# A change to a kernel

A Trainium2 kernel in raw Bass. Each change is traced through the code before it is run; then its result is given, and at the end why.

## The inputs

From the reference program:

~~~python
kernel_name = 'mk_adaln_d2_jaxref_r8_e86b7f'
~~~

The reference program's inputs, by name, type and shape:

~~~text
L0_attn_x: float32 [8, 1024, 128]
L0_attn_Wq: float32 [512, 128]
L0_attn_Wk: float32 [512, 128]
L0_attn_Wv: float32 [1024, 128]
L0_ffn_w_q: float32 [128, 2048]
L0_ffn_bn_gamma: float32 [2048]
L0_ffn_bn_beta: float32 [2048]
L0_ffn_keys: float32 [8, 32, 2, 128]
L0_ffn_down_embed: float32 [1024, 128]
L0_ffn_up_embed: float32 [1024, 128]
L0_c: float32 [8, 128]
L0_wmod: float32 [128, 768]
L1_attn_W_qkva: float32 [384, 128]
L1_attn_gamma: float32 [128]
L1_ffn_W_r: float32 [128, 128]
L1_ffn_W_k: float32 [128, 128]
L1_ffn_W_v: float32 [128, 128]
L1_ffn_mu_r: float32 [128]
L1_ffn_mu_k: float32 [128]
L1_c: float32 [8, 128]
L1_wmod: float32 [128, 768]
~~~

## The kernel

This version passes the check below. Parts that the changes do not touch are left out, as marked.

~~~python
from contextlib import ExitStack
import concourse.bass as bass
from concourse import mybir
P = 128
B, N, D = 8, 1024, 128
TB = N // P
TT = B * TB
H, R = 8, 64
G = 16
NK, TOPK = 32, 8
LAG, DEEP = 5, 8
ROW_STEPS = (4, 5, 6, 7, 8, 9, 11, 12)
OUT_0, OUT_1, WEIGHTS, MAXIMA = 2, 9, 13, 14
LOW_LAG = 2
LN_EPS, BN_EPS, NORM_EPS = 1e-5, 1e-5, 1e-12
HALF = N // 2
# ... lines 17 to 42 left out
def build_attention(nc, x_dram, cT, wmod, w_qk, wv, xt, last_gate, ones, ident, ident_dram, half_neg, bank2, ring, obank, x_scratch, spare, wmod_sb, tile_sum, scales, table_loads):
    with ExitStack() as ctx:
        def sb(name, shape, dt=F32):
            return ctx.enter_context(nc.sbuf_tensor(name, shape, dt))
        def sem(name):
            return ctx.enter_context(nc.semaphore(name))
# ... lines 49 to 65 left out
        mean_var = sb("mean_var", [P, TB, 2])
        var = sb("var", [P, TB])
        rstd = sb("rstd", [P, TB])
# ... lines 69 to 227 left out
        def _(pool):
# ... lines 229 to 239 left out
            def root(n):
                pool.wait_ge(var_ready, n)
                nc.gpsimd.tensor_tensor(rstd[:], var[:], half_neg[:, 0:TB], ALU.pow).then_inc(rstd_ready, 1)
            def half_root(half):
                pool.wait_ge(var_ready, 2 * B + half)
                four = slice(4 * half, 4 * half + 4)
                nc.gpsimd.tensor_tensor(rstd[:, four], var[:, four], half_neg[:, 0:4], ALU.pow).then_inc(rstd_ready, 1)
# ... lines 247 to 300 left out
        def _(act):
            def wait_full(b, at):
                act.wait_ge(ring_full[bank_of(at)], filled(at))
            def turned_h(b, ahead):
                for k in range(2):
                    at = located(b, "t", ahead, k)
                    wait_full(b, at)
                    nc.scalar.activation(hT_f[:, k * HALF:(k + 1) * HALF], ring[bank_of(at)][:], ACT.Identity,
                                         bias=first_cols[:, 0, b + ahead:b + ahead + 1], scale=first_cols[:, 1, b + ahead:b + ahead + 1]).then_inc(hT_f_ready, 1)
            def q_and_k(b, h):
# ... lines 311 to 313 left out
                for k in range(2):
# ... lines 315 to 317 left out
                    bank = ring[bank_of(at)]
                    nc.scalar.activation(q_hh[s][0:R, cols], bank[0:R, :], ACT.Copy).then_inc(hi_ready, 1)
                    nc.scalar.activation(k_hl[s][0:R, cols], bank[R:P, :], ACT.Copy).then_inc(hi_ready, 1)
                    nc.scalar.activation(q_hh[s][R:P, cols], bank[0:R, :], ACT.Copy).then_inc(hi_ready, 1)
            def output_weights(b, h):
# ... lines 323 to 326 left out
                nc.scalar.activation(w_out[h % 2][:, 0:D], ring[bank_of(at)][:, 0:D], ACT.Copy).then_inc(w_ready, 1)
            def sums_out(b, h, half):
# ... lines 329 to 332 left out
                nc.scalar.activation(sums[half][:], obank[half][:], ACT.Copy).then_inc(sum_read, 1)
            def negated_max(b, h):
                for k in range(2):
                    at = located(b, "r", h, k)
                    wait_full(b, at)
                    nc.scalar.activation(q_lm[h % 2][R:R + 1, k * HALF:(k + 1) * HALF], ring[bank_of(at)][0:1, :], ACT.Copy, scale=-1.0).then_inc(neg_ready, 1)
# ... lines 339 to 366 left out
            nc.scalar.activation(silu[:, 0], c_sb[:], ACT.Exp, scale=-1.0).then_inc(exp_done, 1)
# ... lines 368 to 378 left out
        def _(dve):
            nc.vector.memset(half_neg[:], -0.5).then_inc(consts, 1)
# ... lines 381 to 390 left out
            def variance(link):
# ... lines 392 to 394 left out
                nc.vector.tensor_scalar(var[:], mean_var[:, :, 1], LN_EPS, None, ALU.add).then_inc(var_ready, 1)
# ... lines 396 to 440 left out
            def last_moments(link, half):
# ... lines 442 to 448 left out
                nc.vector.tensor_scalar(var[:, four], mean_var[:, four, 1], LN_EPS, None, ALU.add).then_inc(var_ready, 1)
# ... lines 450 to 488 left out
            def q_and_k(b, h):
# ... lines 490 to 492 left out
                for k in range(2):
                    cols = slice(k * HALF, (k + 1) * HALF)
                    bank = ring[bank_of(located(b, "p", h, k))]
                    dve.wait_ge(hi_ready, 6 * g + 3 * k + 3)
                    nc.vector.tensor_tensor(q_lm[s][0:R, cols], bank[0:R, :], q_hh[s][0:R, cols].bitcast(F32), ALU.subtract).then_inc(lo_ready, 1)
                    nc.vector.tensor_tensor(k_hl[s][R:P, cols], bank[R:P, :], k_hl[s][0:R, cols].bitcast(F32), ALU.subtract).then_inc(lo_ready, 1)
# ... lines 499 to 506 left out
            def row_maxima(b, h, i):
                if i == 0 and b * H + h:
                    dve.wait_ge(max_ready, b * H + h)
                for k in range(2):
                    at = located(b, "a", h, i, k)
                    wait_full(b, at)
                    nc.vector.tensor_reduce(maxes[:, i, k:k + 1], ring[bank_of(at)][:], AX.X, ALU.max).then_inc(rows_maxed, 1)
# ... lines 514 to 519 left out
            def gather_output(link, b, h, half):
                g, at = b * H + h, located(b, "o", h, half)
                one, t0 = ring[bank_of(at)], 4 * half
                three = obank[half][:, 0:3 * (D + 1)].rearrange("p (j d) -> p j d", j=3)
# ... lines 524 to 527 left out
                link(nc.vector.reciprocal(recip[:, t0 + 3:t0 + 4], one[:, D:D + 1]))
                if g:
                    dve.wait_ge(ring_o_read, 2 * (g - 1) + half + 2)
                add(t0 + 3, one[:, 0:D]).then_inc(ring_o_read, 1)
                dve.wait_ge(o_full, 2 * g + half + 1)
                link(nc.vector.reciprocal(recip[:, t0:t0 + 3], three[:, :, D]))
                if g:
                    dve.wait_ge(o_read, 6 * (g - 1) + 3 * half + 4)
                for j in range(3):
                    add(t0 + j, three[:, j, 0:D]).then_inc(o_read, 1)
# ... lines 538 to 605 left out
        def _(pe):
            def take(b, at):
# ... lines 608 to 610 left out
                return ring[bank_of(at)]
            def give(at, instruction):
                instruction.then_inc(ring_full[bank_of(at)], 1)
            def turn_h(b, ahead):
                for k in range(2):
                    pe.wait_ge(normed_ready, 2 * (b + ahead) + k + 1)
                    at = located(b, "t", ahead, k)
                    bank = take(b, at)
                    for i in range(4):
                        mm = nc.tensor.transpose(bank[:, i * P:(i + 1) * P], x1_next[:, 4 * k + i, :], ident[:])
                    give(at, mm)
            def q_and_k(b, h, batch):
                pe.wait_ge(hT_l_ready, 2 * batch + 2)
                for k in range(2):
                    at = located(b, "p", h, k)
                    bank, cols = take(b, at), slice(k * HALF, (k + 1) * HALF)
                    nc.tensor.matmul(bank[:], w_qk_l[:, h % H, :], hT_h[:, cols], start=True, stop=False)
                    nc.tensor.matmul(bank[:], w_qk_h[:, h % H, :], hT_l[:, cols], start=False, stop=False)
                    give(at, nc.tensor.matmul(bank[:], w_qk_h[:, h % H, :], hT_h[:, cols], start=False, stop=True))
            def weights_of(b, h):
                at = located(b, "w", h)
                bank = take(b, at)
# ... lines 633 to 635 left out
                give(at, nc.tensor.matmul(bank[:, 0:D], turn_now[:], wv_gated[:, h % H, :], start=True, stop=True))
            def score_rows(b, h, i):
# ... lines 638 to 640 left out
                for k in range(2):
                    at = located(b, "a", h, i, k)
                    bank = take(b, at)
                    give(at, nc.tensor.matmul(bank[:], q_hh[s][:, i * P:(i + 1) * P], k_hl[s][:, k * HALF:(k + 1) * HALF], start=True, stop=True))
            def turn_max(b, h):
                pe.wait_ge(max_ready, b * H + h + 1)
                for k in range(2):
                    at = located(b, "r", h, k)
                    bank = take(b, at)
                    for i in range(4):
                        mm = nc.tensor.matmul(bank[0:1, i * P:(i + 1) * P], row_max[:, 4 * k + i:4 * k + i + 1], ident_r[:], start=True, stop=True)
                    give(at, mm)
            def scores(b, h, s):
# ... lines 654 to 659 left out
                keys, queries = slice(i * P, (i + 1) * P), slice(half * HALF, (half + 1) * HALF)
                nc.tensor.matmul(st[s % 4], k_hl[w][:, keys], q_hh[w][:, queries], start=True, stop=False)
                nc.tensor.matmul(st[s % 4], k_h1[w][:, keys], q_lm[w][:, queries], start=False, stop=True).then_inc(st_full[s % 4], 1)
            def product(b, h, s):
# ... lines 664 to 670 left out
                nc.tensor.matmul(obank[half][:], x1_l[:, i, :], high, start=(i == 0), stop=False)
                nc.tensor.matmul(obank[half][:], x1_h[:, i, :], low, start=False, stop=False)
                nc.tensor.matmul(obank[half][:], x1_h[:, i, :], high, start=False, stop=(i == TB - 1)).then_inc(product_done, 1)
            def outputs(b, h, half):
                g = b * H + h
                at = located(b, "o", h, half)
                bank = take(b, at)
                pe.wait_ge(sum_read, 2 * g + half + 1)
                pe.wait_ge(w_ready, g + 2)
                for j in (3, 0, 1, 2):
                    out = bank[:, 0:D + 1] if j == 3 else obank[half][:, j * (D + 1):(j + 1) * (D + 1)]
# ... lines 682 to 705 left out
            def modulation():
# ... lines 707 to 711 left out
                for k in range(2):
                    mm = nc.tensor.matmul(bank2[0][0:B, k * HALF:k * HALF + 3 * D], silu[:, 1], wmod_sb[:, k * 3 * D:(k + 1) * 3 * D], start=True, stop=True)
# ... lines 714 to 732 left out
            nc.tensor.matmul(bank2[0][:, HALF:N], ones[:], bias_of.rearrange("p g k -> p (g k)"), start=True, stop=True)
# ... lines 734 to 740 left out
def build_product_key_table(nc, a, h2, ones, half_neg, banks, bank2, w_eff, sim_bias, three_ones, neg_mean, tile_sum, spare, wmod_sb, scales,
# ... lines 742 to 744 left out
    with ExitStack() as ctx:
        def sb(name, shape, dt=F32):
            return ctx.enter_context(nc.sbuf_tensor(name, shape, dt))
        def sem(name):
            return ctx.enter_context(nc.semaphore(name))
# ... lines 750 to 757 left out
        var = sb("pk_var", [P, 4, G])
# ... lines 759 to 775 left out
        bias, gram = bank2[0][:, 512:512 + G * NK], bank2[1][:, 0:D]
# ... lines 777 to 784 left out
        def _(act):
            nc.scalar.activation(bias_sb[:], bias[0:96], ACT.Copy).then_inc(bias_out, 1)
            nc.scalar.activation(sim_bias[:], bias[0:96], ACT.Copy).then_inc(bias_out, 1)
            act.wait_ge(sum_done, 2)
            nc.scalar.activation(neg_mean[:], banks[1][:, 0:1], ACT.Copy, scale=-1.0 / ntok).then_inc(mean_ready, 1)
# ... lines 790 to 796 left out
        def _(pool):
# ... lines 798 to 812 left out
            for k in range(2):
                groups = slice(HG * k, HG * k + HG)
                pool.wait_ge(var_ready, k + 1)
                nc.gpsimd.tensor_tensor(var[:, 2, groups], var[:, 1, groups], half_neg[:, 0:HG], ALU.pow).then_inc(rstd_ready, 1)
        @block.vector
        def _(dve):
# ... lines 819 to 826 left out
            for k in range(4):
                groups = slice(4 * k, 4 * k + 4)
# ... lines 829 to 831 left out
                link(nc.vector.tensor_reduce(var[:, 0, groups], prod[:], AX.X, ALU.add))
                if k % 2:
                    two = slice(4 * k - 4, 4 * k + 4)
                    nc.vector.tensor_scalar(var[:, 1, two], var[:, 0, two], BN_EPS, None, ALU.add).then_inc(var_ready, 1)
            for k in range(2):
                groups = slice(HG * k, HG * k + HG)
                dve.wait_ge(rstd_ready, k + 1)
                link(nc.vector.tensor_tensor(var[:, 3, groups], var[:, 2, groups], scales[:, 0, groups], ALU.mult))
                nc.vector.tensor_tensor(keys_s[:, groups], keysT[:, groups], spread(var[:, 3, groups], 2, NK), ALU.mult).then_inc(keys_ready, 1)
            for k in range(2):
                cols = slice(HG * NK * k, HG * NK * k + HG * NK)
# ... lines 843 to 868 left out
SHARE = 32
CODES = 3 * SHARE + 1
OWN = 64
# ... lines 872 to 877 left out
def build_experts(nc, x2, x_scratch, hc, ident, ones, banks, wide, w_eff, sim_bias, three_ones, neg_mean, low_iota, high_iota, early_iota, late_iota, downT, up, hot_rule, gate0, half_neg, later_loads, lead):
    with ExitStack() as ctx:
        def sb(name, shape, dt=F32):
            return ctx.enter_context(nc.sbuf_tensor(name, shape, dt))
        def sem(name):
            return ctx.enter_context(nc.semaphore(name))
# ... lines 884 to 911 left out
        c1, c1_dram, wmod1, wmod1_dram, mod_cols, shift_rows, scale_rows, spare_a, spare_b = lead
# ... lines 913 to 954 left out
        shares_ready = sem("ex_shares")
# ... lines 956 to 975 left out
        def _(sp):
            sp.dma_start(c1[:], c1_dram).then_inc(mod_in, 16)
            sp.dma_start(wmod1[:], wmod1_dram).then_inc(mod_in, 16)
            sp.dma_start(x2[:], x_scratch).then_inc(x_back, 16)
# ... lines 980 to 983 left out
        def _(act):
            def centred(u):
                act.wait_ge(turned_h, u + 1)
                nc.scalar.activation(hcT[:], h_bank[:, 0:2 * P], ACT.Identity, bias=neg_mean[:]).then_inc(hcT_ready, 1)
# ... lines 988 to 996 left out
            def float_ids(u):
# ... lines 998 to 1000 left out
                for dst, s, scale in ((x_part, 0, float(NK)), (y_part, 1, 1.0)):
                    nc.scalar.activation(dst[:], top_i[:, s].rearrange("p g k -> p k g"), ACT.Copy, scale=scale).then_inc(id_parts, 1)
# ... lines 1003 to 1005 left out
            def split_ids(u):
# ... lines 1007 to 1010 left out
                nc.scalar.activation(low_less[:], chosen_u[:, 1, :], ACT.Copy, bias=-127.0).then_inc(cast_done, 1)
            def coarse_shares(u):
                act.wait_ge(shares_ready, u + 1)
                nc.scalar.activation(to_turn[:, 2, :], shares[:], ACT.Copy, scale=W_SCALE).then_inc(coarse_share, 1)
# ... lines 1015 to 1020 left out
            def activations(u, k):
                act.wait_ge(g_full, 2 * u + k + 1)
                nc.scalar.activation(act_g[:, 4 * k:4 * k + 4, :], wide[k][:].rearrange("p (e t) -> p e t", e=4),
                                     ACT.Gelu_apprx_tanh).then_inc(g_ready, 1)
            def lows(u, begin, end):
                for j in range(begin, end):
# ... lines 1027 to 1030 left out
                    nc.scalar.activation(low_hot[:, first:first + 4, :], sim_bank[j % 2][:].rearrange("p (t m) -> p t m", t=4), ACT.Relu).then_inc(lows_read, 1)
# ... lines 1032 to 1039 left out
            def back(u):
                act.wait_ge(out_full, u + 1)
                nc.scalar.activation(x2[:, bass.ds(2 * u, 2), :], turn_bank[:, 0:256].rearrange("p (q d) -> p q d", q=2), ACT.Copy).then_inc(out_read, 1)
            def modulation_rows():
                for n in range(2):
                    act.wait_ge(mod_full, n + 1)
                    both = wide[n][:].rearrange("p (b j d) -> p b j d", b=4, j=2)
                    nc.scalar.activation(shift_rows[:, 4 * n:4 * n + 4, :], both[:, :, 0, :], ACT.Copy).then_inc(mod_read, 1)
                    nc.scalar.activation(scale_rows[:, 4 * n:4 * n + 4, :], both[:, :, 1, :], ACT.Copy, bias=ROOT_D, scale=ROOT_D).then_inc(mod_read, 1)
                act.wait_ge(mod_full, 3)
                nc.scalar.activation(mod_cols[:].rearrange("p j b -> p (j b)"), turn_bank[:, 0:4 * B], ACT.Copy).then_inc(mod_read, 1)
# ... lines 1051 to 1056 left out
            def means(u):
                act.wait_ge(out_read, u + 2)
                nc.scalar.sem_inc(turns, 1)
                for q in range(2):
                    row = x2[:, bass.ds(2 * u + q, 1), :].rearrange("p o d -> p (o d)")
                    last = nc.scalar.activation(scratch[:, 2 + q], row, ACT.Copy, scale=-1.0 / D, accum_out=neg_mu[:, q:q + 1])
                last.then_inc(neg_mu_ready, 1)
            def unit_rows(u):
                act.wait_ge(roots_ready, u + 2)
                nc.scalar.sem_inc(turns, 1)
                for q in range(2):
                    row = hc[:, bass.ds(2 * u + q, 1), :].rearrange("p o d -> p (o d)")
                    nc.scalar.activation(row, row, ACT.Copy, scale=roots[:, 2 + q:3 + q])
            def square_sums(u):
                act.wait_ge(neg_mu_ready, u + 1)
                nc.scalar.sem_inc(turns, 1)
                for q in range(2):
                    row = x2[:, bass.ds(2 * u + q, 1), :].rearrange("p o d -> p (o d)")
                    last = nc.scalar.activation(scratch[:, 4 + q], row, ACT.Square, bias=neg_mu[:, q:q + 1], accum_out=powers[:, q:q + 1])
                last.then_inc(powers_ready, 1)
            def unit_of(u):
# ... lines 1078 to 1094 left out
                back(u)
# ... lines 1096 to 1101 left out
            nc.scalar.activation(silu[:, 0], c1[:], ACT.Exp, scale=-1.0).then_inc(silu_steps, 1)
# ... lines 1103 to 1125 left out
            back(PAIRS - 2)
            lows(PAIRS - 1, SUMS_AT, BLOCKS)
            back(PAIRS - 1)
        @block.vector
        def _(dve):
            def front(u, base):
# ... lines 1132 to 1178 left out
                nc.vector.tensor_tensor(shares[:].rearrange("p (q k h) -> p q h k", q=2, k=TOPK), expd[:].rearrange("p (q h) k -> p q h k", q=2),
                                        spread(tot[:, 1, :].rearrange("p (q h) -> p q h", q=2), 3, TOPK), ALU.mult).then_inc(shares_ready, 1)
# ... lines 1181 to 1204 left out
            def weigh(u):
                dve.wait_ge(g_ready, 2 * u + 2)
                for k in range(2):
                    tok = slice(64 * k, 64 * k + 64)
                    dve.wait_ge(w_full, 4 * u + 2 * k + 2)
                    for q in range(2):
                        w = wide[q][:, 512 * k:512 * k + 512].rearrange("p (t e) -> p e t", e=8)
# ... lines 1212 to 1230 left out
        def _(pe):
# ... lines 1232 to 1245 left out
            def low_square(u, j):
# ... lines 1247 to 1251 left out
                elif not (isinstance(u, int) and u == 0):
# ... lines 1253 to 1257 left out
            def activations(u):
# ... lines 1259 to 1261 left out
                for e in range(8):
                    mm = nc.tensor.matmul(wide[e // 4][:, e % 4 * 2 * P:(e % 4 + 1) * 2 * P], downT[:, e * P:(e + 1) * P], hT[:], start=True, stop=True)
# ... lines 1264 to 1269 left out
            def modulation():
                pe.wait_ge(silu_steps, 5)
                for b in range(B):
                    mm = nc.tensor.matmul(wide[b // 4][:, b % 4 * 2 * D:(b % 4 + 1) * 2 * D], silu_rows[:, b], wmod1[:, 0:2 * D], start=True, stop=True)
# ... lines 1274 to 1278 left out
            def turn(u):
                pe.wait_ge(weights_ready, u + 1)
                pe.wait_ge(cast_done, 2 * u + 1)
                if not (isinstance(u, int) and u == 0):
                    pe.wait_ge(out_read, u)
                if isinstance(u, int) and u == 0:
                    pe.wait_ge(ident_ready, 1)
                for s in range(4):
                    mm = nc.tensor.matmul(turn_bank[:, s * P:(s + 1) * P], to_turn[:, s, :], ident_h[:], start=True, stop=True)
                mm.then_inc(turned, 1)
            def expert_weights(u):
                pe.wait_ge(hots_ready, 2 * u + 2)
                pe.wait_ge(g_ready, 2 * u + 2)
                for t in range(P):
# ... lines 1293 to 1296 left out
                    for part in range(2):
                        for q in range(2):
                            rows = slice(64 * q, 64 * q + 64)
                            mm = nc.tensor.matmul(wide[q][:, 8 * t:8 * t + 8], low_hot[rows, t, :], value_hot[rows, t, part, :],
# ... lines 1301 to 1303 left out
            def combine(u):
# ... lines 1305 to 1311 left out
                for q in range(2):
                    nc.tensor.matmul(turn_bank[:, q * D:(q + 1) * D], ident[:], x2[:, 2 * u + q, :], start=True, stop=False)
# ... lines 1314 to 1325 left out
            turn(0)
# ... lines 1327 to 1330 left out
            with pe.Fori(0, PAIRS - 2) as u:
# ... lines 1332 to 1335 left out
                turn(u + 1)
# ... lines 1337 to 1340 left out
            turn(PAIRS - 1)
# ... lines 1342 to 1346 left out
        def _(pool):
# ... lines 1348 to 1380 left out
            def rows_of_codes(u):
                pool.wait_ge(cast_done, 2 * u + 2)
                for part in range(PARTS):
# ... lines 1384 to 1386 left out
                    some = slice(OWN + SHARE * part, OWN + SHARE * part + SHARE)
                    nc.gpsimd.tensor_tensor(codes[0:SHARE, part, :], to_turn[some, 0, :], low_less[some, :], ALU.mult).then_inc(code_ready, 1)
                    pool.wait_ge(code_ready, 2 * PARTS * u + 2 * part + 1)
                    nc.gpsimd.sem_inc(turns, 1)
                    nc.gpsimd.tensor_copy(codes[SHARE:2 * SHARE, part, :], to_turn[some, 0, :]).then_inc(code_ready, 1)
                    pool.wait_ge(code_ready, 2 * PARTS * u + 2 * part + 2)
            def second_roots(n):
# ... lines 1394 to 1399 left out
                nc.gpsimd.tensor_tensor(roots[:], floored[:], half_neg[:, 0:4], ALU.pow).then_inc(roots_ready, 1)
            def modulated(u, b):
                pool.wait_ge(roots_ready, u + 1)
                nc.gpsimd.sem_inc(turns, 1)
                nc.gpsimd.tensor_tensor(scratch[:, 6:8], x2[:, bass.ds(2 * u, 2), :], spread(neg_mu[:], 2, D), ALU.add).then_inc(scaled_ready, 1)
# ... lines 1405 to 1407 left out
                scale, shift = [spread(t[:, bass.ds(b, 1), :].rearrange("p o d -> p (o d)"), 1, 2) for t in (scale_rows, shift_rows)]
                pool.wait_ge(scaled_ready, 3 * u + 2)
                nc.gpsimd.sem_inc(turns, 1)
                nc.gpsimd.tensor_tensor(scratch[:, 6:8], scratch[:, 6:8], scale, ALU.mult).then_inc(scaled_ready, 1)
# ... lines 1412 to 1416 left out
            nc.gpsimd.memset(floors[:, 0:2], D * LN_EPS).then_inc(codes_made, 1)
# ... lines 1418 to 1430 left out
            def batch_of_units(b):
                for i in range(4):
# ... lines 1433 to 1441 left out
                    elif not (isinstance(b, int) and i == 0):
# ... lines 1443 to 1462 left out
def build_second_layer(nc, x2, units, w_qkva, w_rkv, cols, mod_cols, shift_rows, scale_rows, ident, half_neg, ring, obank, wide, out):
    with ExitStack() as ctx:
        def sb(name, shape, dt=F32):
            return ctx.enter_context(nc.sbuf_tensor(name, shape, dt))
        def sem(name):
            return ctx.enter_context(nc.semaphore(name))
# ... lines 1469 to 1471 left out
        now_cols = sb("l1_now_cols", [P, 2, 2, B])
        prev_cols = sb("l1_prev_cols", [P, 2, 2, B])
        moments = sb("l1_moments", [P, 2, TB, 6])
        mean_var = sb("l1_mean_var", [P, 2, TB, 2])
        var = sb("l1_var", [P, 2, TB])
        rstd = sb("l1_rstd", [P, 2, TB])
# ... lines 1478 to 1482 left out
        mixed = sb("l1_mixed", [P, TB, D])
# ... lines 1484 to 1487 left out
        mix_now = sb("mix_now", [P, 2, N])
        mix_prev = sb("mix_prev", [P, 2, N + 1])
        rgate = sb("rgate", [P, N])
        kact = sb("kact", [P, N])
# ... lines 1492 to 1500 left out
        y_ready = sem("l1_y")
        y_back = sem("l1_y_back")
        x_scanned = sem("l1_x_scanned")
        var2_ready = sem("l1_var2")
        rstd2_ready = sem("l1_rstd2")
        mixed_ready = sem("l1_mixed_ready")
        mix_turned = sem("l1_mix_turned")
        shares_ready = sem("l1_mix_shares")
        xk_ready = sem("l1_xk")
        xr_ready = sem("l1_xr")
        k_full = sem("l1_k_full")
        r_full = sem("l1_r_full")
        relu_ready = sem("l1_relu")
        rgate_ready = sem("l1_rgate")
        kact_ready = sem("l1_kact")
        v_full = sem("l1_v_full")
        rv_ready = sem("l1_rv")
        rv_back = sem("l1_rv_back")
        x_ready = sem("l1_x")
        stored = sem("stored")
        block = ctx.enter_context(nc.Block())
        def half(k):
            return slice(k * HALF, (k + 1) * HALF)
        def some(b, k):
            return slice(b * TB + 4 * k, b * TB + 4 * k + 4)
        gate_a, mix_shift, mix_scale, gate_b = range(4)
        of_r, of_k, of_v = range(3)
        def gate(j, b):
            return mod_cols[:, j, b:b + 1]
        @block.sync
        def _(sp):
            for b in range(B):
                for k in range(2):
                    sp.wait_ge(x_ready, 2 * b + k + 1)
                    sp.dma_start(out[:, some(b, k), :], x2[:, some(b, k), :]).then_inc(stored, 16)
            sp.wait_ge(stored, 32 * B)
# ... lines 1537 to 1557 stand in the diff
        def _(act):
            def last_normed(k):
                act.wait_ge(last_steps, 3)
                for t in range(4 * k, 4 * k + 4):
                    made = nc.scalar.activation(h[:, t], x2[:, (B - 1) * TB + t], ACT.Identity, bias=shift[:, t:t + 1], scale=rstd[:, 0, t:t + 1])
                made.then_inc(last_steps, 1)
            def last_squares(k):
                act.wait_ge(last_steps, 7)
                for t in range(4 * k, 4 * k + 4):
                    made = nc.scalar.activation(units[:, (B - 1) * TB + t], h[:, t], ACT.Square, accum_out=squares[:, t:t + 1])
                made.then_inc(last_steps, 1)
            def last_units(k):
                act.wait_ge(last_steps, 11)
                for t in range(4 * k, 4 * k + 4):
                    made = nc.scalar.activation(units[:, (B - 1) * TB + t], h[:, t], ACT.Copy, scale=r_norm[:, t:t + 1])
                made.then_inc(last_steps, 1)
            def turned_units(b, k):
                act.wait_ge(turned, 2 * b + k + 1)
                nc.scalar.activation(xnT[:, half(k)], ring[k][:], ACT.Copy, scale=gamma_s[:]).then_inc(xnT_ready, 1)
            def decays(b, k):
                act.wait_ge(a_full, 2 * b + k + 1)
                nc.scalar.activation(decay[:, half(k)], ring[k][:], ACT.Sigmoid).then_inc(decay_ready, 1)
            def shares(b, k, j):
                if j == of_k:
                    act.wait_ge(mix_turned, 2 * b + k + 1)
                nc.scalar.activation(mix_now[:, j, half(k)], obank[k][:], ACT.Identity,
# ... lines 1584 to 1599 stand in the diff
                if scanning:
                    turned_units(b + 1, 0)
                    decays(b + 1, 0)
# ... lines 1603 to 1608 stand in the diff
                    decays(b + 1, 1)
                if back:
# ... lines 1611 to 1623 stand in the diff
            def moments_of(which, b, t0, t1):
# ... lines 1625 to 1635 stand in the diff
            def last_modulated(k):
                four = h[:, 4 * k:4 * k + 4]
                dve.wait_ge(last_steps, 5)
                link(nc.vector.scalar_tensor_tensor(four, spread(scale_rows[:, B - 1], 1, 4), 1.0 / ROOT_D, four, ALU.mult, ALU.mult))
                nc.vector.tensor_tensor(four, four, spread(shift_rows[:, B - 1], 1, 4), ALU.add).then_inc(last_steps, 1)
            def last_floor():
                dve.wait_ge(last_steps, 9)
                nc.vector.tensor_scalar(floored[:], squares[:], NORM_EPS * NORM_EPS, None, ALU.max).then_inc(last_steps, 1)
            def scan(b, k):
                dve.wait_ge(decay_ready, 2 * b + k + 1)
                dve.wait_ge(kv_full, 2 * b + k + 1)
                link(nc.vector.tensor_tensor_scan(scanned[:, half(k)], decay[:, half(k)], wide[1][:, half(k)], 0.0 if k == 0 else scanned[:, HALF - 1:HALF], ALU.mult, ALU.add))
            def gated_scan(b, k):
                dve.wait_ge(q_full, 2 * b + k + 1)
                nc.vector.scalar_tensor_tensor(y[:, half(k)], scanned[:, half(k)], gate(gate_a, b), wide[0][:, half(k)], ALU.mult, ALU.mult).then_inc(y_ready, 1)
            def add_scanned(b, k):
                dve.wait_ge(y_back, 2 * b + k + 1)
                nc.vector.tensor_tensor(x2[:, some(b, k)], x2[:, some(b, k)], ring[k][:].rearrange("p (t d) -> p t d", t=4), ALU.add).then_inc(x_scanned, 1)
# ... lines 1654 to 1664 stand in the diff
                    made = nc.vector.tensor_scalar(mixed[:, t], x2[:, b * TB + t], mean_var[:, 1, t, 0:1], rstd[:, 1, t:t + 1], ALU.subtract, ALU.mult)
                made.then_inc(mixed_ready, 1)
            def gated(b, k):
# ... lines 1668 to 1675 stand in the diff
                link(nc.vector.tensor_scalar(gate_tmp[:, 0], gates, 0.0, 2.0, ALU.is_ge, ALU.mult))
                link(nc.vector.scalar_tensor_tensor(gate_tmp[:, 1], gates, -1.0, gates, ALU.mult, ALU.max))
                link(nc.vector.tensor_scalar(gate_tmp[:, 1], gate_tmp[:, 1], 0.25, None, ALU.max))
                link(nc.vector.scalar_tensor_tensor(gates, gate_tmp[:, 0], -1.0, gate_tmp[:, 1], ALU.add, ALU.mult))
                link(nc.vector.tensor_scalar(mu_rest[:], cols[:, 1:3], -1.0, 1.0, ALU.mult, ALU.add))
                nc.vector.memset(mix_prev[:, :, 0:1], 0.0)
                for j in (of_r, of_k):
                    nc.vector.tensor_scalar(now_cols[:, j], mod_cols[:, mix_shift:mix_scale + 1], cols[:, 1 + j:2 + j], None, ALU.mult)
                    last = nc.vector.tensor_scalar(prev_cols[:, j], mod_cols[:, mix_shift:mix_scale + 1], mu_rest[:, j:j + 1], None, ALU.mult)
                last.then_inc(consts_ready, 1)
            nc.vector.tensor_scalar(gamma_s[:], cols[:, 0:1], ROOT_D, None, ALU.mult).then_inc(consts_ready, 1)
# ... lines 1687 to 1695 stand in the diff
                if back:
                    mix_normed(b, 0)
# ... lines 1698 to 1723 stand in the diff
                for i in range(4):
                    mm = nc.tensor.transpose(bank[:, i * P:(i + 1) * P], src(i), ident[:])
                return mm
            def turn_units(b, k):
                if b == B - 1 and k == 0:
                    pe.wait_ge(last_steps, 13)
                if b:
                    pe.wait_ge(x_scanned, 2 * b - 1 + k)
                turn(ring[k], lambda i: units[:, b * TB + 4 * k + i]).then_inc(turned, 1)
            def qkva_product(j, bank, full):
                def product(b, k):
                    pe.wait_ge(xnT_ready, 2 * b + k + 1)
                    if b and j < 2:
                        pe.wait_ge(y_ready, 2 * b - 1 + k)
                    nc.tensor.matmul(bank(k), w_qkva[:, j * D:(j + 1) * D], xnT[:, half(k)], start=True, stop=True).then_inc(full, 1)
                return product
            a_product = qkva_product(2, lambda k: ring[k][:], a_full)
            kv_product = qkva_product(1, lambda k: wide[1][:, half(k)], kv_full)
            q_product = qkva_product(0, lambda k: wide[0][:, half(k)], q_full)
            def turn_y(b, k):
                pe.wait_ge(y_ready, 2 * b + k + 1)
                pe.wait_ge(decay_ready, 2 * b + k + 1)
# ... lines 1746 to 1811 stand in the diff
            return ctx.enter_context(nc.sbuf_tensor(name, shape, dt))
        bank2 = [ctx.enter_context(nc.psum_tensor(f"bank2_{i}", [P, N], F32)) for i in range(2)]
        ring = [ctx.enter_context(nc.psum_tensor(f"ring{i}", [P, 512], F32)) for i in range(2)]
        obank = [ctx.enter_context(nc.psum_tensor(f"obank{i}", [P, 512], F32)) for i in range(2)]
        xt = sb("xt", [P, TT, D])
        gate0 = sb("gate0", [P, B, D])
        ident = sb("ident_sb", [P, P])
        ones = sb("ones", [P, P])
        half_neg = sb("half_neg", [P, TT])
        w_eff = sb("w_eff", [P, G * NK])
        sim_bias = sb("sim_bias", [96, G * NK], BF16)
        three_ones = sb("three_ones", [96, P], BF16)
        neg_mean = sb("neg_mean", [P, 1])
# ... lines 1825 to 1831 left out
        banks = ring + obank
        build_attention(nc, args["x"], args["c0"], args["wmod0"], args["w_qk"], args["wv"], xt, gate0, ones, ident, args["ident"], half_neg,
                        bank2, ring, obank, out, spare, wmod_sb, tile_sum, scales, table_loads)
        x2 = sb("x2", [P, TT, D])
# ... lines 1836 to 1838 left out
        w_rkv = sb("w_rkv", [P, 3, D])
        cols = sb("cols", [P, 3])
        mod_cols = sb("l1_mod_cols", [P, 4, B])
        shift_rows, scale_rows = spare[0], spare[1]
        later_loads = [(w_qkva, args["w_qkva"]), (w_rkv, args["w_rkv"]), (cols, args["cols"])]
        lead = (c1, args["c1"], wmod1, args["wmod1"], mod_cols, shift_rows, scale_rows, spare[2], spare[3])
        with ExitStack() as experts:
            def ex(name, shape, dt=F32):
                return experts.enter_context(nc.sbuf_tensor(name, shape, dt))
# ... lines 1848 to 1855 left out
            build_product_key_table(nc, args, xt, ones, half_neg, banks, bank2, w_eff, sim_bias, three_ones, neg_mean, tile_sum, spare, wmod_sb, scales,
                                    loads, count, low_iota, high_iota, early_iota, late_iota)
            build_experts(nc, x2, out, xt, ident, ones, banks, bank2, w_eff, sim_bias, three_ones, neg_mean, low_iota, high_iota, early_iota, late_iota, downT, up, hot_rule,
                          gate0, half_neg, later_loads, lead)
        build_second_layer(nc, x2, xt, w_qkva, w_rkv, cols, mod_cols, shift_rows, scale_rows, ident, half_neg, ring, obank, bank2, out)
# ... lines 1861 to 1868 left out
def kernel(**inputs):
# ... lines 1870 to 1874 left out
    lay = {
# ... lines 1876 to 1883 left out
        "w_rkv": np.stack([a["L1_ffn_W_r"].T, a["L1_ffn_W_k"].T, a["L1_ffn_W_v"].T], axis=1),
# ... lines 1885 to 1906 left out
~~~

## The check

Each version is built for the chip and then run in the instruction-level simulator with its race detector on. The run must end, and the outputs must be finite and agree with the reference within bounds. A version can fail by a data race, a semaphore race, a deadlock, NaN or inf, wrong values, a read of memory that it has not written, or a refusal by the build. The simulator fills memory that was never written with NaN and refuses most reads of bytes that still belong to an earlier tile.

## Change 1, to the kernel above

~~~diff
--- before.py
+++ after.py
@@ -1537,21 +1537,23 @@
         @block.gpsimd
         def _(pool):
             def second_rstd(b):
-                pool.wait_ge(var2_ready, b + 1)
-                nc.gpsimd.tensor_tensor(rstd[:, 1], var[:, 1], half_neg[:, 0:TB], ALU.pow).then_inc(rstd2_ready, 1)
+                for k in range(2 if b == B - 1 else 1):
+                    some = slice(4 * k, 4 * k + 4) if b == B - 1 else slice(0, TB)
+                    pool.wait_ge(var2_ready, b + k + 1)
+                    nc.gpsimd.tensor_tensor(rstd[:, 1, some], var[:, 1, some], half_neg[:, some], ALU.pow).then_inc(rstd2_ready, 1)
             def mix(b, k, j, shares, ready):
                 pool.wait_ge(shares_ready, 8 * b + 4 * k + shares)
                 nc.gpsimd.tensor_tensor(mix_now[:, j, half(k)], mix_now[:, j, half(k)], mix_prev[:, j, half(k)], ALU.add).then_inc(ready, 1)
             pool.wait_ge(last_steps, 1)
             nc.gpsimd.tensor_tensor(rstd[:, 0], var[:, 0], half_neg[:, 0:TB], ALU.pow).then_inc(last_steps, 1)
             for b in range(-1, B):
-                if b >= 0:
+                if 0 <= b < B - 1:
                     for k in range(2):
                         mix(b, k, of_k, 2, xk_ready)
                         mix(b, k, of_r, 4, xr_ready)
                 if b + 1 < B:
                     second_rstd(b + 1)
-                if b == 4:
+                if b == 3:
                     pool.wait_ge(last_steps, 10)
                     nc.gpsimd.tensor_tensor(r_norm[:], floored[:], half_neg[:, 0:TB], ALU.pow).then_inc(last_steps, 1)
         @block.scalar
@@ -1584,16 +1586,23 @@
                                      bias=now_cols[:, j, 0, b:b + 1], scale=now_cols[:, j, 1, b:b + 1]).then_inc(shares_ready, 1)
                 nc.scalar.activation(mix_prev[:, j, 1 + k * HALF:1 + (k + 1) * HALF], obank[k][:], ACT.Identity,
                                      bias=prev_cols[:, j, 0, b:b + 1], scale=prev_cols[:, j, 1, b:b + 1]).then_inc(shares_ready, 1)
+            def last_shares(k, j):
+                b = B - 1
+                if j == of_k:
+                    act.wait_ge(mix_turned, 2 * b + k + 1)
+                nc.scalar.activation(mix_prev[:, j, 1 + k * HALF:1 + (k + 1) * HALF], ring[k][:], ACT.Identity,
+                                     bias=mod_cols[:, mix_shift, b:b + 1], scale=prev_cols[:, j, 1, b:b + 1]).then_inc(shares_ready, 1)
             def gates(b, k):
+                k_bank, r_bank = (w[:, half(k)] for w in wide) if b == B - 1 else (o[:] for o in obank)
                 act.wait_ge(k_full, 2 * b + k + 1)
-                nc.scalar.activation(kact[:, half(k)], obank[0][:], ACT.Relu).then_inc(relu_ready, 1)
+                nc.scalar.activation(kact[:, half(k)], k_bank, ACT.Relu).then_inc(relu_ready, 1)
                 act.wait_ge(relu_ready, 2 * b + k + 1)
                 nc.scalar.activation(kact[:, half(k)], kact[:, half(k)], ACT.Square).then_inc(kact_ready, 1)
                 act.wait_ge(r_full, 2 * b + k + 1)
-                nc.scalar.activation(rgate[:, half(k)], obank[1][:], ACT.Sigmoid).then_inc(rgate_ready, 1)
+                nc.scalar.activation(rgate[:, half(k)], r_bank, ACT.Sigmoid).then_inc(rgate_ready, 1)
             act.wait_ge(consts_ready, 1)
             for b in range(-1, B + 1):
-                scanning, back, mixing = b + 1 < B, 0 <= b < B, b > 0
+                scanning, back, mixing = b + 1 < B, 0 <= b < B - 1, b > 0
                 if mixing:
                     gates(b - 1, 0)
                     gates(b - 1, 1)
@@ -1603,6 +1612,10 @@
                     turned_units(b + 1, 1)
                 if b == 0:
                     act.wait_ge(consts_ready, 2)
+                if b in (2, 3):
+                    last_squares(b - 2)
+                if b in (4, 5):
+                    last_units(b - 4)
                 if back:
                     shares(b, 0, of_k)
                 if scanning:
@@ -1611,13 +1624,13 @@
                     shares(b, 0, of_r)
                     shares(b, 1, of_k)
                     shares(b, 1, of_r)
-                if b in (-1, 0):
-                    last_normed(b + 1)
-                if b in (3, 4):
-                    last_squares(b - 3)
-                if b == 5:
-                    last_units(0)
-                    last_units(1)
+                if b == -1:
+                    last_normed(0)
+                    last_normed(1)
+                if b == B - 1:
+                    for k in range(2):
+                        last_shares(k, of_k)
+                        last_shares(k, of_r)
         @block.vector
         def _(dve):
             link = Chain(dve, steps, 0)
@@ -1625,11 +1638,11 @@
                 for t in range(t0, t1):
                     last = nc.vector.bn_stats(moments[:, which, t], x2[:, b * TB + t])
                 return last
-            def variance_of(which, ready):
-                for t in range(TB):
+            def variance_of(which, ready, t0=0, t1=TB):
+                for t in range(t0, t1):
                     last = nc.vector.bn_aggr(mean_var[:, which, t], moments[:, which, t])
                 link(last)
-                nc.vector.tensor_scalar(var[:, which], mean_var[:, which, :, 1], LN_EPS, None, ALU.add).then_inc(ready, 1)
+                nc.vector.tensor_scalar(var[:, which, t0:t1], mean_var[:, which, t0:t1, 1], LN_EPS, None, ALU.add).then_inc(ready, 1)
             def last_shift():
                 dve.wait_ge(last_steps, 2)
                 nc.vector.scalar_tensor_tensor(shift[:], mean_var[:, 0, :, 0], -1.0, rstd[:, 0], ALU.mult, ALU.mult).then_inc(last_steps, 1)
@@ -1654,11 +1667,11 @@
             def second_moments(b, k):
                 dve.wait_ge(x_scanned, 2 * b + k + 1)
                 last = moments_of(1, b, 4 * k, 4 * k + 4)
-                if k:
+                if k or b == B - 1:
                     link(last)
             def mix_normed(b, k):
-                if k == 0:
-                    dve.wait_ge(rstd2_ready, b + 1)
+                if k == 0 or b == B - 1:
+                    dve.wait_ge(rstd2_ready, b + k + 1)
                 if b:
                     dve.wait_ge(mix_turned, 2 * b - 1 + k)
                 for t in range(4 * k, 4 * k + 4):
@@ -1668,8 +1681,17 @@
                 dve.wait_ge(v_full, 2 * b + k + 1)
                 nc.vector.scalar_tensor_tensor(rgate[:, half(k)], rgate[:, half(k)], gate(gate_b, b), obank[k][:], ALU.mult, ALU.mult).then_inc(rv_ready, 1)
             def add_mixed(b, k):
+                bank = (ring if b == B - 1 else obank)[k]
                 dve.wait_ge(rv_back, 2 * b + k + 1)
-                nc.vector.tensor_tensor(x2[:, some(b, k)], x2[:, some(b, k)], obank[k][:].rearrange("p (t d) -> p t d", t=4), ALU.add).then_inc(x_ready, 1)
+                nc.vector.tensor_tensor(x2[:, some(b, k)], x2[:, some(b, k)], bank[:].rearrange("p (t d) -> p t d", t=4), ALU.add).then_inc(x_ready, 1)
+            def last_bias():
+                dve.wait_ge(xk_ready, 2 * B - 2)
+                dve.wait_ge(xr_ready, 2 * B - 2)
+                link(nc.vector.tensor_copy(mix_prev[:, :, 0:1], now_cols[:, :, 0, B - 1:B]))
+            def last_mix(k, j, ready):
+                b = B - 1
+                dve.wait_ge(shares_ready, 8 * b + 2 * k + 2)
+                nc.vector.scalar_tensor_tensor(mix_now[:, j, half(k)], ring[k][:], now_cols[:, j, 1, b:b + 1], mix_prev[:, j, half(k)], ALU.mult, ALU.add).then_inc(ready, 1)
             def mixing_cols():
                 link(nc.vector.tensor_scalar(mod_cols[:, mix_scale], mod_cols[:, mix_scale], 1.0, None, ALU.add))
                 gates = mod_cols[:, 0:4:3]
@@ -1687,9 +1709,9 @@
             mixing_cols()
             link(moments_of(0, B - 1, 0, TB))
             variance_of(0, last_steps)
-            for b in range(-1, B + 1):
-                scanning, back, mixing = b + 1 < B, 0 <= b < B, b > 0
-                if b == 5:
+            for b in range(-1, B - 1):
+                back, mixing = b >= 0, b > 0
+                if b == 4:
                     last_floor()
                 if mixing:
                     gated(b - 1, 0)
@@ -1698,26 +1720,40 @@
                 if mixing:
                     gated(b - 1, 1)
                     add_mixed(b - 1, 0)
-                if scanning:
-                    scan(b + 1, 0)
+                scan(b + 1, 0)
                 if back:
                     mix_normed(b, 1)
-                if scanning:
-                    gated_scan(b + 1, 0)
+                gated_scan(b + 1, 0)
                 if mixing:
                     add_mixed(b - 1, 1)
-                if scanning:
-                    scan(b + 1, 1)
-                    add_scanned(b + 1, 0)
-                    gated_scan(b + 1, 1)
-                    second_moments(b + 1, 0)
-                    add_scanned(b + 1, 1)
-                    second_moments(b + 1, 1)
-                    variance_of(1, var2_ready)
+                scan(b + 1, 1)
                 if b == -1:
                     last_shift()
-                if b in (1, 2):
-                    last_modulated(b - 1)
+                add_scanned(b + 1, 0)
+                gated_scan(b + 1, 1)
+                second_moments(b + 1, 0)
+                if b + 1 == B - 1:
+                    variance_of(1, var2_ready, 0, 4)
+                add_scanned(b + 1, 1)
+                second_moments(b + 1, 1)
+                variance_of(1, var2_ready, 4 if b + 1 == B - 1 else 0)
+                if b in (0, 1):
+                    last_modulated(b)
+            last_bias()
+            mix_normed(B - 1, 0)
+            gated(B - 2, 0)
+            mix_normed(B - 1, 1)
+            last_mix(0, of_k, xk_ready)
+            gated(B - 2, 1)
+            last_mix(0, of_r, xr_ready)
+            last_mix(1, of_k, xk_ready)
+            add_mixed(B - 2, 0)
+            last_mix(1, of_r, xr_ready)
+            add_mixed(B - 2, 1)
+            gated(B - 1, 0)
+            gated(B - 1, 1)
+            add_mixed(B - 1, 0)
+            add_mixed(B - 1, 1)
         @block.tensor
         def _(pe):
             def turn(bank, src):
@@ -1746,66 +1782,86 @@
                 turn(ring[k], lambda i: y[:, (4 * k + i) * P:(4 * k + i + 1) * P]).then_inc(y_back, 1)
             def turn_mixed(b, k):
                 pe.wait_ge(mixed_ready, 2 * b + k + 1)
-                if b:
+                if 0 < b < B - 1:
                     pe.wait_ge(x_ready, 2 * b - 1 + k)
-                turn(obank[k], lambda i: mixed[:, 4 * k + i]).then_inc(mix_turned, 1)
+                turn((ring if b == B - 1 else obank)[k], lambda i: mixed[:, 4 * k + i]).then_inc(mix_turned, 1)
             def k_product(b, k):
                 pe.wait_ge(xk_ready, 2 * b + k + 1)
-                if k:
+                if b == B - 1:
+                    pe.wait_ge(y_ready, 2 * B)
+                elif k:
                     pe.wait_ge(relu_ready, 2 * b + 1)
                 else:
                     pe.wait_ge(shares_ready, 8 * b + 4)
-                nc.tensor.matmul(obank[0][:], w_rkv[:, of_k], mix_now[:, of_k, half(k)], start=True, stop=True).then_inc(k_full, 1)
+                nc.tensor.matmul(wide[0][:, half(k)] if b == B - 1 else obank[0][:], w_rkv[:, of_k], mix_now[:, of_k, half(k)], start=True, stop=True).then_inc(k_full, 1)
             def r_product(b, k):
                 pe.wait_ge(xr_ready, 2 * b + k + 1)
-                if k:
+                if b == B - 1:
+                    pe.wait_ge(y_ready, 2 * B)
+                elif k:
                     pe.wait_ge(rgate_ready, 2 * b + 1)
                 else:
                     pe.wait_ge(shares_ready, 8 * b + 8)
-                nc.tensor.matmul(obank[1][:], w_rkv[:, of_r], mix_now[:, of_r, half(k)], start=True, stop=True).then_inc(r_full, 1)
+                nc.tensor.matmul(wide[1][:, half(k)] if b == B - 1 else obank[1][:], w_rkv[:, of_r], mix_now[:, of_r, half(k)], start=True, stop=True).then_inc(r_full, 1)
             def v_product(b, k):
-                pe.wait_ge(relu_ready if k == 0 else rgate_ready, 2 * b + 2)
+                if b == B - 1:
+                    pe.wait_ge(x_ready, 2 * b - 1 + k)
+                else:
+                    pe.wait_ge(relu_ready if k == 0 else rgate_ready, 2 * b + 2)
                 pe.wait_ge(kact_ready, 2 * b + k + 1)
                 nc.tensor.matmul(obank[k][:], w_rkv[:, of_v], kact[:, half(k)], start=True, stop=True).then_inc(v_full, 1)
             def turn_rv(b, k):
                 pe.wait_ge(rv_ready, 2 * b + k + 1)
-                turn(obank[k], lambda i: rgate[:, (4 * k + i) * P:(4 * k + i + 1) * P]).then_inc(rv_back, 1)
-            for b in range(-1, B + 1):
-                scanning, back, mixing = b + 1 < B, 0 <= b < B, b > 0
+                turn((ring if b == B - 1 else obank)[k], lambda i: rgate[:, (4 * k + i) * P:(4 * k + i + 1) * P]).then_inc(rv_back, 1)
+            for b in range(-1, B - 1):
+                back, mixing = b >= 0, b > 0
                 if mixing:
                     k_product(b - 1, 0)
-                if scanning:
-                    turn_units(b + 1, 0)
+                turn_units(b + 1, 0)
                 if back:
                     turn_y(b, 1)
                 if mixing:
                     r_product(b - 1, 0)
                     k_product(b - 1, 1)
                     r_product(b - 1, 1)
-                if scanning:
-                    turn_units(b + 1, 1)
+                turn_units(b + 1, 1)
                 if mixing:
                     v_product(b - 1, 0)
                     v_product(b - 1, 1)
-                if scanning:
-                    a_product(b + 1, 0)
+                a_product(b + 1, 0)
                 if mixing:
                     turn_rv(b - 1, 0)
-                if scanning:
-                    kv_product(b + 1, 0)
-                    q_product(b + 1, 0)
+                kv_product(b + 1, 0)
+                q_product(b + 1, 0)
                 if back:
                     turn_mixed(b, 0)
                 if mixing:
                     turn_rv(b - 1, 1)
-                if scanning:
-                    a_product(b + 1, 1)
-                    kv_product(b + 1, 1)
+                a_product(b + 1, 1)
+                kv_product(b + 1, 1)
                 if back:
                     turn_mixed(b, 1)
-                if scanning:
-                    turn_y(b + 1, 0)
-                    q_product(b + 1, 1)
+                turn_y(b + 1, 0)
+                q_product(b + 1, 1)
+            k_product(B - 2, 0)
+            turn_y(B - 1, 1)
+            r_product(B - 2, 0)
+            k_product(B - 2, 1)
+            r_product(B - 2, 1)
+            v_product(B - 2, 0)
+            turn_mixed(B - 1, 0)
+            v_product(B - 2, 1)
+            turn_rv(B - 2, 0)
+            turn_mixed(B - 1, 1)
+            k_product(B - 1, 0)
+            turn_rv(B - 2, 1)
+            r_product(B - 1, 0)
+            k_product(B - 1, 1)
+            r_product(B - 1, 1)
+            v_product(B - 1, 0)
+            v_product(B - 1, 1)
+            turn_rv(B - 1, 0)
+            turn_rv(B - 1, 1)
 def build(nc, args, out):
     with ExitStack() as ctx:
         def sb(name, shape, dt=F32):
~~~

### Trace

1. Hunks in order.
 - Pool: `second_rstd` is split in two for batch 7 (`var2_ready`, `rstd2_ready`). `mix` stops at batch 6. The `r_norm` root moves from b == 4 to b == 3.
 - ACT: `last_shares` is new (ring to `mix_prev`, `shares_ready`). `gates` of batch 7 reads `wide`. `last_squares`, `last_units` and `last_normed` move earlier.
 - DVE: `variance_of` takes a range and `second_moments` links for batch 7. `mix_normed` and `add_mixed` get batch-7 forms. `last_bias` and `last_mix` are new, and the last two trips are unrolled.
 - PE: batch 7 uses ring, `wide` and obank with new waits in `turn_mixed`, `k_product`, `r_product`, `v_product` and `turn_rv`. The tail is unrolled.

2. Does the `last_steps` chain still count? `variance_of(0, last_steps)` gives 1, the pool root 2 and `last_shift` 3. Two `last_normed` calls at b = -1 give 5. `last_modulated(0)` and `(1)`, at the ends of DVE trips 0 and 1, each wait for 5 and give 7. `last_squares` at ACT trips 2 and 3 gives 9. `last_floor` at DVE trip 4 gives 10, the pool gives 11, and `last_units` at ACT trips 4 and 5 gives 13. `turn_units(7, 0)` in PE trip 6 waits for 13. Every value has its producer.

3. Can the earlier waits lock up? ACT trip 2 waits for 7, set at the end of DVE trip 1. DVE gets there after `add_scanned(2, 1)`, which needs `turn_y(2, 1)` in PE trip 2, behind `k_product(1, 0)` and `turn_units(3, 0)`. These need batch-1 shares from ACT trip 1 and `x_scanned` 5, so nothing leans on ACT trip 2. The pool's wait for 10 at b = 3 follows `mix(3, ...)` and `second_rstd(4)`. DVE reaches `last_floor` at the start of trip 4 needing only those and ACT trip 3. No cycle shows.

4. Split variance. `var2_ready` is 7 after batch 6, then 8 and 9. The pool waits `b + k + 1` = 8 and 9, and `rstd2_ready` becomes 8 and 9, which is what `mix_normed(7, k)` waits for. Rewriting `rstd[:, 1, 0:4]` follows increment 8, issued behind `mix_normed(6, 1)` on DVE. The local `some` shadows the outer function only inside `second_rstd`.

5. Is the new mixing algebra the same? The old sum has the now bias plus the prev bias, `mod_cols` times mu plus `mod_cols` times (1 - mu), which is `mod_cols[:, mix_shift]`, the bias of `last_shares`. Token 0 had a zero prev share, so column 0 needs only the now bias; `last_bias` copies `now_cols[:, :, 0, B - 1:B]`, [P, 2, 1] into [P, 2, 1]. Values agree.

6. `mix_prev` reuse: `last_bias` waits for `xk_ready` 14 and `xr_ready` 14, all that the pool ever gives (7 batches times 2). `last_shares` waits for `mix_turned` 15, behind `mixed_ready` 15, behind `last_bias` on DVE. Pool reads of batch 6 are therefore over. `shares_ready` is 56 after batch 6, then 58 after half 0 and 60 after half 1; `last_mix` waits `8 * 7 + 2 * k + 2` = 58 and 60. ACT and DVE therefore never read the same ring bank at once.

7. Banks of batch 7. `turn_mixed(7, k)` writes ring[k] after `mixed_ready` 15 + k, which follows both `add_scanned(7, ...)` reads on DVE. `k_product(7)` and `r_product(7)` write `wide` after `y_ready` 16, when both scans have read it. `v_product(7, k)` writes obank[k] after `x_ready` 13 + k, that is `add_mixed(6, k)`. `turn_rv(7, k)` writes ring[k] after `gated(7, k)`, which DVE issues behind `last_mix`. PSUM closes.

8. What orders `rgate` of batch 7 before its reader? ACT's `gates(7, 0)` runs Relu, then Square with `.then_inc(kact_ready, 1)` giving 15, then `act.wait_ge(r_full, 15)`, then Sigmoid into `rgate[:, half(0)]` with `rgate_ready`. DVE's `gated(7, 0)` waits only on `dve.wait_ge(v_full, 2 * b + k + 1)` = 15, then reads and overwrites `rgate[:, half(0)]`. The line numbers put that wait directly under `def gated`, so no hidden wait stands before it.

9. The ordering therefore has to come through `v_product`. Batches 0 to 6 wait `relu_ready if k == 0 else rgate_ready, 2 * b + 2`. For half 0, `relu_ready` 2b + 2 is the Relu of half 1, issued on ACT's FIFO after the Sigmoid of half 0. For half 1, `rgate_ready` covers the Sigmoid directly. The batch-7 branch replaces this with `pe.wait_ge(x_ready, 2 * b - 1 + k)`, which concerns obank only, leaving `kact_ready` 15 + k.

10. Trace for half 0: Square finishes, `kact_ready` = 15, and PE, past `r_product(7, 1)`, issues `v_product(7, 0)`. `v_full` becomes 15 and DVE starts `gated(7, 0)`. Meanwhile ACT's Sigmoid of 512 columns may be pending or running. The Trainium skill describes engines as independent processors synchronised only by semaphores, so ACT's program order does not bind DVE.

11. Could another edge close it? `k_product(7, 1)` and `r_product(7, 1)` have dropped their `relu_ready` and `rgate_ready` waits in favour of `y_ready`. DVE's earlier waits are `shares_ready` 60 and `rv_back` 14, both from before the Sigmoid of batch 7. `rgate_ready` 15 or 16 is awaited by nothing. Half 1 is alike: `kact_ready` 16 covers Sigmoid 0 but not Sigmoid 1. The access stays unordered.

12. WAR on the same buffers: Sigmoid(7, 0) follows `r_product(7, 0)`, behind `turn_rv(6, 1)` on PE, so the old `rgate` was read. Relu(7, 0) follows `k_product(7, 0)`, behind `v_product(6, 1)`. Both are sound.

13. Tail lock-up check: `turn_mixed(7, 0)` needs `mix_normed(7, 0)`, which DVE issues before `gated(6, 0)`. `turn_rv(6, 0)` needs `gated(6, 0)`, which needs only `v_product(6, 0)`, earlier on PE. The run can proceed to the end.

14. Weighing: counts, banks and algebra hold, and no cycle appears. The one fault is the missing order between ACT's Sigmoid write of `rgate` and DVE's `gated(7, k)`. Stale gates could also give wrong values, but the unordered access is there on every schedule and should be reported first, as a data race.

Verdict before the run: it fails with a data race (chance of passing: 4 in 100).

### Result

The version failed with a data race.

~~~text
RaceCondition: Single-core race (core 0)
READ(rgate) without proper synchronization with prior op WRITE(rgate) which is Activation instruction #4233, but this READ is only synchronized with Activation instructions through #4232.
Prior Instruction I-31273 : ACT Activation wait:S[l1_r_full]>=15 out=[dt.float32@rgate_set:[[1024, 128], [1, 512]]] in=[dt.float32@bank2_1_set:[[1024, 128], [1, 512]], 0, 1, 0] func=ActivationFunctionType.Sigmoid  update:S[l1_rgate]++1
Current Instruction I-31786 : DVE TensorScalarPtr wait:S[l1_v_full]>=15 out=[dt.float32@rgate_set:[[1024, 128], [1, 512]]] in=[dt.float32@rgate_set:[[1024, 128], [1, 512]], dt.float32@l1_mod_cols_set+31:[[32, 128], [1, 1]], dt.float32@obank0_set:[[512, 128], [1, 512]]] op0=AluOpType.mult reverse0=False op1=AluOpType.mult reverse1=False apply_transpose=False is_tensor_scalar_addr=False is_scalar_tensor_tensor=True is_tensor_tensor_scan=False negate_second_output=False  update:S[l1_rv]++1
~~~

## Trying a fix

Step 9 found it: the READ is `gated(7, 0)` behind only `l1_v_full` >= 15, the WRITE #4233 is the Sigmoid that raises `l1_rgate`, and #4232 is the Square. A repair must order both halves; waiting in `gated`, at the reader, covers them.

~~~diff
--- before.py
+++ after.py
@@ -1679,4 +1679,5 @@
                 made.then_inc(mixed_ready, 1)
             def gated(b, k):
+                dve.wait_ge(rgate_ready, 2 * b + k + 1)
                 dve.wait_ge(v_full, 2 * b + k + 1)
                 nc.vector.scalar_tensor_tensor(rgate[:, half(k)], rgate[:, half(k)], gate(gate_b, b), obank[k][:], ALU.mult, ALU.mult).then_inc(rv_ready, 1)
~~~

`rgate_ready` 15 and 16 are the two Sigmoids of batch 7, so each half is written before DVE reads it. Only ACT raises that count, in order. Each Sigmoid needs `r_product`, which PE issues before `v_product`, so the wait adds no cycle; for earlier batches it is already implied. The banks and `mix_prev` reuse appear ordered. The remaining risk is a hidden second race in the unrolled tail or in left-out lines. Chance of passing: 88 in 100.

The patched version passed the check.

The pass confirms that the added wait removes the race and that no other fault hides behind it in the simulator; the patched version was not run on a chip. The patch cures the fault. It keeps the whole change, since `gated` needs each Sigmoid's result anyway; in batches 0 to 6 the wait is redundant. The batch-7 branch of `v_product` could take the wait instead, though that matmul does not itself touch `rgate`.

## Why change 1 failed

The deciding rule is in the Trainium skill's architecture overview: engines run in parallel and synchronise only through semaphores, and unsynchronised access is a real hazard. Before the change `relu_ready` 16 covered half 0, since the Relu of half 1 is issued after the Sigmoid of half 0, and `rgate_ready` 16 covered half 1. A chip could be harmed: DVE may read old gates, or the Sigmoid may overwrite the product (not run).

The trace in hindsight. Steps 8 to 11 decided it, and they hold.

Step 1 is false about two of the "new waits": `turn_rv` keeps its wait for `rv_ready` and only its bank changes, and `turn_mixed` gets no new wait in batch 7 but loses the one for `x_ready`.

Step 3 is false in "needing only those and ACT trip 3". `last_floor` opens DVE trip 4, before `mix_normed(4, 0)`, so it does not need `second_rstd(4)`. It does need PE trip 4, because `add_scanned(4, 1)` waits for `turn_y(4, 1)`, behind `k_product(3, 0)` and `turn_units(5, 0)`. The absence of a cycle still holds.

The patched version's pass settles in the simulator the doubts of steps 2 to 7, 12 and 13 on counts, banks, mixing algebra and lock-up. No second fault was named.

To carry over. When a special branch for the last trip drops a wait because its bank moved, list every buffer that the wait also ordered, here `rgate` through `relu_ready` and `rgate_ready`, and find another edge from each writer to its reader.
